# A change to a kernel

A Trainium2 kernel in raw Bass. Each change is traced through the code before it is run; then its result is given, and at the end why.

## The inputs

From the reference program:

~~~python
kernel_name = 'mk_gps_d2_gnn_r16_2d9c27'
~~~

The reference program's inputs, by name, type and shape:

~~~text
x: float32 [625, 1024]
src: int32 [20625]
dst: int32 [20625]
edge_type_8: int32 [20625]
L0_gnn_weight: float32 [8, 1024, 1024]
L0_gnn_root: float32 [1024, 1024]
L0_gnn_bias: float32 [1024]
L0_gnn_w_gate: float32 [2048, 1024]
L0_gnn_b_gate: float32 [1024]
L0_mix_W_qkv: float32 [3072, 1024]
L0_mix_b_qkv: float32 [3072]
L0_mix_W_proj: float32 [1024, 1024]
L0_mix_b_proj: float32 [1024]
L0_mix_proj_mat: float32 [64, 64]
L0_ffn_ln_g: float32 [1024]
L0_ffn_ln_b: float32 [1024]
L0_ffn_w1: float32 [256, 1024]
L0_ffn_w2: float32 [1024, 256]
L1_gnn_W: float32 [1024, 1024]
L1_gnn_b: float32 [1024]
L1_mix_Wq: float32 [1024, 1024]
L1_mix_bq: float32 [1024]
L1_mix_Wk: float32 [1024, 1024]
L1_mix_bk: float32 [1024]
L1_mix_Wv: float32 [1024, 1024]
L1_mix_bv: float32 [1024]
L1_mix_Wo: float32 [1024, 1024]
L1_mix_bo: float32 [1024]
L1_mix_P: float32 [64, 64]
L1_ffn_Wg_s: float32 [128, 1024]
L1_ffn_Wu_s: float32 [128, 1024]
L1_ffn_Wd_s: float32 [1024, 128]
L1_ffn_Wg: float32 [8, 128, 1024]
L1_ffn_Wu: float32 [8, 128, 1024]
L1_ffn_Wd: float32 [8, 1024, 128]
L1_ffn_Wr: float32 [8, 1024]
L1_ffn_rb: float32 [8]
~~~

## The kernel

This version passes the check below. Parts that the changes do not touch are left out, as marked.

~~~python
import numpy as np
import concourse.bass as bass
from concourse import mybir
from concourse.alu_op_type import AluOpType as ALU
F32 = mybir.dt.float32
F32R = mybir.dt.float32r
F16 = mybir.dt.float16
BF16 = mybir.dt.bfloat16
I32 = mybir.dt.int32
I16 = mybir.dt.int16
ACT = mybir.ActivationFunctionType
AX = mybir.AxisListType
NODES, D = 625, 1024
P, T = 125, 5
KT = D // 128
REL = 8
EDGES, EC = 20625, 165
NBUCKET = REL * T
GROUP = 256
NGROUP = (EDGES + NBUCKET * (GROUP - 1)) // GROUP
NCHUNK = 2 * NGROUP
HEADS2 = 8
NEXP = 8
HID = 128
FFN0 = 256
NP2 = 626
C1, C2 = 500, 125
H0, H1 = 313, 312
G_PRE0 = 10
G_PROJ = 2
G_REL = 2 * REL
G_GATE = 2
G_PRE1 = 8
G_UP = 4
C_TAIL = 4 + 2 * (NEXP + 1)
NSTREAM = KT * (G_PRE0 + G_PROJ + G_REL + G_GATE + G_PRE1 + G_PROJ + G_UP) + C_TAIL
NST = 4
NSL = 8
B_PRE0, B_PROJ0, B_PRE1, B_PROJ1, NBIAS = 0, 10, 12, 20, 22
def build(nc, a, out):
    PE, DVE, ALE, POOL, SP = nc.tensor, nc.vector, nc.scalar, nc.gpsimd, nc.sync
    sems = {}
    def S(name):
        if name not in sems:
            sems[name] = nc.alloc_semaphore(name)
        return sems[name]
    place = [nc.sbuf_base + (-nc.sbuf_base) % 64]
    def region(size):
        o = place[0]
        place[0] += size + (-size) % 64
        assert place[0] <= nc.sbuf_usable_end, place[0]
        return o
    def at(name, shape, dt, offset):
        return nc.alloc_sbuf_tensor_at(name, shape, dt, offset=offset)
    R_STREAM = region(NST * 2048 + 2 * NSL * 2048)
    R_XT = region(2 * KT * NP2 * 4)
    R_A = region(50176)
    R_XN = region(2 * T * D * 2)
    R_NAT = region(T * D * 4)
    R_RING = region(T * 2048)
    R_EXTRA = region(20480)
    R_CONST = region(6144)
    R_SMALL = region(1536)
    w_stage = at("w_stage", [128, NST, 512], F32, R_STREAM)
    w_hi = at("w_hi", [128, NSL, 512], F32R, R_STREAM + NST * 2048)
    w_lo = at("w_lo", [128, NSL, 512], F32R, R_STREAM + NST * 2048 + NSL * 2048)
    xt_hi = at("xt_hi", [128, KT, NP2], F32R, R_XT)
    xt_lo = at("xt_lo", [128, KT, NP2], F32R, R_XT + KT * NP2 * 4)
    xn_hi = at("xn_hi", [P, T, D], F16, R_XN)
    xn_lo = at("xn_lo", [P, T, D], F16, R_XN + T * D * 2)
    nat = at("nat", [P, T, D], F32, R_NAT)
    ring = at("ring", [P, T, 512], F32, R_RING)
    ps = nc.alloc_psum_tensor("ps", [128, 8, 512], F32)
    cpl = [R_CONST]
    def const(name, shape, dt):
        o = cpl[0]
        n = int(np.prod(shape[1:])) * mybir.dt.size(dt)
        cpl[0] += n + (-n) % 32
        assert cpl[0] <= R_CONST + 6144
        return at(name, shape, dt, o)
    ident = const("ident", [128, 128], F32)
    ident16 = const("ident16", [128, 128], BF16)
    iota_i = const("iota_i", [128, NP2], I16)
    iota16 = const("iota16", [128, NP2], F16)
    iota1_16 = const("iota1_16", [128, NP2], F16)
    ones16 = const("ones16", [128, 128], F16)
    ones = const("ones", [128, 128], F32)
    zero = const("zero", [128, 1], F32)
    ltri = const("ltri", [128, 128], F32)
    spl = [R_SMALL]
    def small(name, shape, dt):
        o = spl[0]
        n = int(np.prod(shape[1:])) * mybir.dt.size(dt)
        spl[0] += n + (-n) % 32
        assert spl[0] <= R_SMALL + 1536, name
        return at(name, shape, dt, o)
    stats = small("stats", [P, T, 2, 6], F32)
    mv = small("mv", [P, T, 2], F32)
    va = small("va", [P, T], F32)
    rs = small("rs", [P, T], F32)
    t5 = small("t5", [P, T], F32)
    dis = small("dis", [P, T], F32)
    flag = small("flag", [128, 1], F32)
    flag_i = small("flag_i", [128, 1], I32)
    gam = small("gam", [128, 2], F32)
    rgam = small("rgam", [128, 2], F32)
    qcur = small("qcur", [128, 1], I32)
    qbit = small("qbit", [128, 1], I32)
    qcand = small("qcand", [128, 1], I32)
    qcnt = small("qcnt", [128, 1], F32)
    qok = small("qok", [128, 1], I32)
    qs = small("qs", [128, 1], F32)
    qrs = small("qrs", [128, 1], F32)
    pre = nc.dram_tensor("pre", [G_PRE0, T, P, 512], F32, kind="Internal").ap()
    x1p = nc.dram_tensor("x1p", [P, T * D], F32, kind="Internal").ap()
    c_dram = nc.dram_tensor("c_dram", [P, T * NODES], F32, kind="Internal").ap()
    lanes = {"pe": PE, "dve": DVE, "act": ALE}
    phase_no = [0]
    def meet():
        phase_no[0] += 1
        for n, e in lanes.items():
            e.drain().then_inc(S("ph_" + n), 1)
        for n, e in lanes.items():
            for o in lanes:
                if o != n:
                    e.wait_ge(S("ph_" + o), phase_no[0])
    seq = {}
    def nxt(name, by=1):
        seq[name] = seq.get(name, 0) + by
        return seq[name]
    def sig(ins, name):
        ins.then_inc(S(name), 1)
        return (name, nxt(name))
    def dma(dst, src, name, eng=None):
        (eng or ALE).dma_start(dst, src).then_inc(S(name), 16)
        return (name, nxt(name, 16))
    def dma_after(mark, dst, src, name):
        ALE.wait_ge(S(mark[0]), mark[1])
        return dma(dst, src, name)
    def wait(eng, *marks):
        for name, v in marks:
            eng.wait_ge(S(name), v)
    stream = a["stream"]
    def load_chunk(c, q):
        SP.wait_ge(S("split_done"), c + 1)
        SP.dma_start(w_stage[:, q % NST, :],
                     stream[bass.ds(c, 1)].rearrange("a p f -> p (a f)")).then_inc(S(f"landed{q % NST}"), 16)
    nloop = NSTREAM // NSL
    with SP.Fori(0, nloop) as i:
        for q in range(NSL):
            load_chunk(i * NSL + q, q)
    for q in range(NSTREAM - nloop * NSL):
        load_chunk(nloop * NSL + q, q)
    POOL.iota(iota_i[:], pattern=[[1, NP2]], base=0, channel_multiplier=0)
    POOL.memset(ident[:], 0.0)
    POOL.memset(ones[:], 1.0)
    POOL.memset(zero[:], 0.0)
    POOL.drain()
    POOL.affine_select(out=ident[:], in_=ident[:], compare_op=ALU.not_equal, fill=1.0, base=0,
                       pattern=[[-1, 128]], channel_multiplier=1)
    POOL.affine_select(out=ltri[:], in_=ones[:], compare_op=ALU.is_gt, fill=0.0, base=0,
                       pattern=[[1, 128]], channel_multiplier=-1)
    POOL.drain().then_inc(S("consts"), 1)
    POOL.sem_inc(S("split_done"), NST)
    def split_chunk(c, q, turn):
        POOL.wait_ge(S(f"landed{q % NST}"), 16 * turn)
        POOL.wait_ge(S("w_used"), c + 1)
        POOL.tensor_tensor(w_hi[:, q, :], w_stage[:, q % NST, :], zero[:].to_broadcast([128, 512]),
                           ALU.add).then_inc(S("hi_done"), 1)
        POOL.wait_ge(S("hi_done"), c + 1)
        POOL.tensor_tensor(w_lo[:, q, :], w_stage[:, q % NST, :], w_hi[:, q, :].bitcast(F32),
                           ALU.subtract).then_inc(S("split_done"), 1)
    with POOL.Fori(0, nloop) as i:
        for q in range(NSL):
            split_chunk(i * NSL + q, q, 2 * i + q // NST + 1)
    for q in range(NSTREAM - nloop * NSL):
        split_chunk(nloop * NSL + q, q, 2 * nloop + q // NST + 1)
    PE.sem_inc(S("w_used"), NSL)
    DVE.wait_ge(S("consts"), 1)
    DVE.tensor_copy(iota16[:], iota_i[:])
    DVE.tensor_scalar(iota1_16[:], iota_i[:], 1.0, None, ALU.add)
    DVE.tensor_copy(ident16[:], ident[:])
    DVE.memset(ones16[:], 1.0)
    done = {"chunks": 0, "groups": 0}
    DVE.sem_inc(S("bank_free"), T)
    def ln(src, dst):
        for m in range(T):
            for h in range(2):
                DVE.bn_stats(stats[:, m, h, :], src[:, m, h * 512:(h + 1) * 512])
        DVE.drain()
        for m in range(T):
            DVE.bn_aggr(mv[:, m, :], stats[:, m, :, :])
        DVE.drain()
        DVE.tensor_scalar(va[:], mv[:, :, 1], 1e-5, None, ALU.add)
        mk = sig(DVE.drain(), "dve_step")
        wait(ALE, mk)
        mk = sig(ALE.activation(t5[:], va[:], ACT.Sqrt), "act_step")
        wait(DVE, mk)
        newton_rsqrt()
        for m in range(T):
            DVE.tensor_scalar(dst[:, m, :], src[:, m, :], mv[:, m, 0:1], rs[:, m:m + 1],
                              ALU.subtract, ALU.mult)
        DVE.drain()
    def newton_rsqrt():
        DVE.reciprocal(rs[:], t5[:])
        DVE.drain()
        DVE.tensor_tensor(t5[:], rs[:], rs[:], ALU.mult)
        DVE.drain()
        DVE.tensor_tensor(t5[:], t5[:], va[:], ALU.mult)
        DVE.drain()
        DVE.tensor_scalar(t5[:], t5[:], -0.5, 1.5, ALU.mult, ALU.add)
        DVE.drain()
        DVE.tensor_tensor(rs[:], rs[:], t5[:], ALU.mult)
        DVE.drain()
    def transpose_split(src, width, nk, hi, lo):
        free = []
        for k in range(nk):
            b = 2 * (k % 4)
            if k >= 4:
                wait(PE, free[k - 4])
            for m in range(T):
                dst = ps[0:width, b, m * P:(m + 1) * P] if m < 4 else ps[0:width, b + 1, 0:P]
                t_ = PE.transpose(dst, src[:, m, k * width:(k + 1) * width], ident[0:P, 0:P])
            mk = sig(t_, "tr_full")
            wait(ALE, mk)
            ALE.activation(hi[0:width, k, 0:C1], ps[0:width, b, 0:C1], ACT.Copy)
            mk = sig(ALE.activation(hi[0:width, k, C1:NODES], ps[0:width, b + 1, 0:C2], ACT.Copy), "tr_hi")
            wait(DVE, mk)
            DVE.tensor_tensor(lo[0:width, k, 0:C1], ps[0:width, b, 0:C1],
                              hi[0:width, k, 0:C1].bitcast(F32), ALU.subtract)
            free.append(sig(DVE.tensor_tensor(lo[0:width, k, C1:NODES], ps[0:width, b + 1, 0:C2],
                                              hi[0:width, k, C1:NODES].bitcast(F32), ALU.subtract), "tr_lo"))
    def three(dst, l_hi, l_lo, r_hi, r_lo, first, last):
        PE.matmul(dst, l_hi, r_hi, start=first, stop=False)
        PE.matmul(dst, l_hi, r_lo, start=False, stop=False)
        return PE.matmul(dst, l_lo, r_hi, start=False, stop=last)
    def dense_pe(g, c0, g0, extra_wait=None, between=None):
        for k in range(KT):
            if extra_wait:
                extra_wait(k)
            PE.wait_ge(S("split_done"), NST + c0 + g * KT + k + 1)
            for m in range(T):
                if k == 0:
                    PE.wait_ge(S("bank_free"), (g + g0) * T + m + 1)
                last = three(ps[0:P, m, :], xt_hi[:, k, m * P:(m + 1) * P], xt_lo[:, k, m * P:(m + 1) * P],
                             w_hi[:, k, :], w_lo[:, k, :], k == 0, k == KT - 1)
                if m == T - 1:
                    last.then_inc(S("w_used"), 1)
                elif k == KT - 1:
                    last.then_inc(S("bank_full"), 1)
            if between:
                between(k)
    def wait_bank(eng, g, m, c0, g0):
        if m < T - 1:
            eng.wait_ge(S("bank_full"), (g + g0) * (T - 1) + m + 1)
        else:
            eng.wait_ge(S("w_used"), NSL + c0 + (g + 1) * KT)
    def dense_to_pre(groups, bias0, side=None):
        c0, g0 = done["chunks"], done["groups"]
        tag = f"pre{g0}"
        bias_t = at("bias_" + tag, [P, 512], F32, R_EXTRA)
        for m in range(T):
            ALE.sem_inc(S(f"st{tag}_{m}"), 16)
        with ALE.Fori(0, groups) as g:
            ALE.wait_ge(S("bank_free"), (g + g0) * T + T)
            ALE.dma_start(bias_t[:], a["bias"][bass.ds(g + bias0, 1), :].to_broadcast([P, 512])).then_inc(S("b" + tag), 16)
# ... lines 267 to 269 left out
        def evacuate(g):
            DVE.wait_ge(S("b" + tag), 16 * g + 16)
            for m in range(T):
                wait_bank(DVE, g, m, c0, g0)
                DVE.wait_ge(S(f"st{tag}_{m}"), 16 * g + 16)
                DVE.tensor_tensor(ring[:, m, :], ps[0:P, m, :], bias_t[:], ALU.add).then_inc(S("bank_free"), 1)
        if side is None:
            with PE.Fori(0, groups) as g:
                dense_pe(g, c0, g0)
            with DVE.Fori(0, groups) as g:
                evacuate(g)
        else:
            side(lambda g, between=None: dense_pe(g, c0, g0, between=between), evacuate)
        for m in range(T):
            ALE.wait_ge(S(f"st{tag}_{m}"), 16 * groups + 16)
# ... lines 285 to 308 left out
    def attention(layer, group0, pmt):
        tag = f"at{layer}_"
        o = [R_XT]
        def tmp(name, shape, dt=F32):
            n = int(np.prod(shape[1:])) * 4
            p_ = o[0]
            o[0] += n + (-n) % 64
            assert o[0] <= R_XT + 2 * KT * NP2 * 4
            return at(tag + name, shape, dt, p_)
        qk = [tmp(f"qk{i}", [P, 2, T, 128]) for i in range(2)]
        vx = [tmp(f"vx{i}", [P, T, 130]) for i in range(2)]
# ... lines 320 to 332 left out
        mk = sig(DVE.drain(), "dve_step")
# ... lines 334 to 338 left out
        def load(h):
            b = h % 2
            if h >= 2:
                wait(ALE, freed[h - 2])
            for i, dst in enumerate((qk[b][:, 0], qk[b][:, 1], vx[b][:, :, 0:128])):
                g = group0 + 2 * i + h // 4
                c = (h % 4) * 128
                loads[h] = dma(dst, pre[g, :, :, c:c + 128].rearrange("t p f -> p t f"), tag + f"ld{b}")
        load(0)
        for h in range(HEADS2):
# ... lines 349 to 352 left out
            for i in range(2):
                for m in range(T):
                    dst = ps[:, 2 * i, m * P:(m + 1) * P] if m < 4 else ps[:, 2 * i + 1, 0:P]
                    t_ = PE.transpose(dst, qk[b][:, i, m, :], ident[0:P, 0:P])
                mk = sig(t_, tag + "pe")
                eng = (DVE, ALE)[i]
                wait(eng, mk)
                sc = scale if layer else 1.0
                if i == 0:
                    DVE.tensor_scalar(qt[:, 0, 0:C1], ps[:, 0, 0:C1], sc, None, ALU.mult)
                    mq = sig(DVE.tensor_scalar(qt[:, 0, C1:NODES], ps[:, 1, 0:C2], sc, None, ALU.mult), tag + "dve")
                else:
                    ALE.activation(qt[:, 1, 0:C1], ps[:, 2, 0:C1], ACT.Copy, scale=sc)
                    mkk = sig(ALE.activation(qt[:, 1, C1:NODES], ps[:, 3, 0:C2], ACT.Copy, scale=sc), tag + "act")
            wait(PE, mq, mkk, mk_bd)
            for i in range(2):
                for m in range(T):
                    dst = ps[0:P, 4 + i, m * 128:(m + 1) * 128] if m < 4 else ps[0:P, 6, i * 128:(i + 1) * 128]
                    t_ = PE.matmul(dst, qt[:, i, m * P:(m + 1) * P], bd[:], start=True, stop=True)
            mk = sig(t_, tag + "pe")
            wait(DVE, mk)
            fview = ft[:].rearrange("p i t f -> p (i t) f")
            if layer:
# ... lines 376 to 378 left out
                mf = sig(DVE.tensor_scalar(ft[:, :, 4, :], ps[0:P, 6, 0:256].rearrange("p (i f) -> p i f", i=2), 0.0, 1e-6,
                                           ALU.max, ALU.add), tag + "dve")
            else:
                for i in range(2):
                    DVE.tensor_reduce(mx[:, i, 0:8], ps[0:P, 4 + i, :].rearrange("p (t f) -> p t f", f=64), AX.X, ALU.max)
                DVE.tensor_reduce(mx[:, :, 8:10], ps[0:P, 6, 0:256].rearrange("p (i t f) -> p i t f", i=2, f=64), AX.X, ALU.max)
                DVE.drain()
                for i in range(2):
                    DVE.tensor_tensor(ft[:, i, 0:4, :].rearrange("p t (s f) -> p (t s) f", s=2),
                                      ps[0:P, 4 + i, :].rearrange("p (t f) -> p t f", f=64),
                                      mx[:, i, 0:8].unsqueeze(2).to_broadcast([P, 8, 64]), ALU.subtract)
                mf = sig(DVE.tensor_tensor(ft[:, :, 4, :].rearrange("p i (s f) -> p i s f", s=2),
                                           ps[0:P, 6, 0:256].rearrange("p (i s f) -> p i s f", i=2, f=64),
                                           mx[:, :, 8:10].unsqueeze(3).to_broadcast([P, 2, 2, 64]), ALU.subtract),
                         tag + "dve")
                wait(ALE, mf)
                mf = sig(ALE.activation(fview, fview, ACT.Exp, scale=scale, bias=eps_t[:]), tag + "act")
            wait(PE, mf)
            for m in range(T):
                dst = ps[:, 0, m * P:(m + 1) * P] if m < 4 else ps[:, 1, 0:P]
                t_ = PE.transpose(dst, ft[:, 0, m, :], ident[0:P, 0:P])
            mk = sig(t_, tag + "pe")
            wait(ALE, mk)
            ALE.activation(qft[:, 0:C1], ps[:, 0, 0:C1], ACT.Copy)
            mq = sig(ALE.activation(qft[:, C1:NODES], ps[:, 1, 0:C2], ACT.Copy), tag + "act")
            for m in range(T):
                t_ = PE.matmul(ps[:, 7, 0:130], ft[:, 1, m, :], vx[b][:, m, :], start=(m == 0), stop=(m == T - 1))
# ... lines 406 to 414 left out
            for m in range(T):
                t_ = PE.matmul(ps[0:P, 2 + m // 3, 130 * (m % 3):130 * (m % 3) + 130], qft[:, m * P:(m + 1) * P], kv[:],
                               start=True, stop=True)
            mk = sig(t_, tag + "pe")
            wait(DVE, mk)
# ... lines 420 to 432 left out
    mk = dma(nat[:], a["x"].rearrange("(t p) d -> p t d", p=P), "ld_x")
# ... lines 434 to 436 left out
    DVE.drain()
    DVE.tensor_tensor(xn_lo[:], nat[:], xn_hi[:], ALU.subtract)
    meet()
    transpose_split(nat, 128, KT, xt_hi, xt_lo)
    meet()
    adj = at("adj", [P, T, NBUCKET * P], I16, R_A)
    o_ = [R_A, R_EXTRA + 2048]
    def tmp(name, shape, dt, w=0):
        n = int(np.prod(shape[1:])) * mybir.dt.size(dt)
        p_ = o_[w]
        o_[w] += n + (-n) % 32
        assert o_[w] <= (R_A + 50176, R_EXTRA + 20480)[w], name
        return at(name, shape, dt, p_)
    scan = tmp("scan", [P, NBUCKET, EC], F32)
    key_hot = tmp("key_hot", [P, NBUCKET, EC], BF16)
    ed_src, ed_dst, ed_typ, e_posi, e_tmpi = (tmp(n, [P, EC], I32) for n in ("ed_src", "ed_dst", "ed_typ", "e_posi", "e_tmpi"))
    e_tile, e_key, e_pos = (tmp(n, [P, EC], F32) for n in ("e_tile", "e_key", "e_pos"))
    b_tot, b_beg, b_off = (tmp(n, [P, NBUCKET], F32) for n in ("b_tot", "b_beg", "b_off"))
    b_grp, b_cum = (tmp(n, [128, NBUCKET], F32) for n in ("b_grp", "b_cum"))
    b_grpi = tmp("b_grpi", [128, NBUCKET], I32)
    gcol = tmp("gcol", [1, NGROUP], F32)
    gb = at("gb", [1, NGROUP, NBUCKET], F32, R_A)
    e_src1, e_dl1, e_lo, e_hi = (tmp(n, [P, EC], F32, 1) for n in ("e_src1", "e_dl1", "e_lo", "e_hi"))
    goff = tmp("goff", [1, NGROUP], I32, 1)
    hot_lo = [tmp(f"hot_lo{i}", [P, 128], F16, 1) for i in range(4)]
    hot_hi = [tmp(f"hot_hi{i}", [P, 2, NCHUNK], F16, 1) for i in range(4)]
# ... lines 463 to 466 left out
    def bucket_counts():
        wait(DVE, mk_edges)
        DVE.tensor_scalar(e_tile[:], ed_dst[:], float(P), None, ALU.is_ge)
        DVE.tensor_scalar(e_src1[:], ed_src[:], 1.0, None, ALU.add)
        DVE.drain()
        for j in range(2, T):
            DVE.tensor_scalar(e_key[:], ed_dst[:], float(j * P), None, ALU.is_ge)
            DVE.drain()
            DVE.tensor_tensor(e_tile[:], e_tile[:], e_key[:], ALU.add)
            DVE.drain()
        DVE.tensor_scalar(e_dl1[:], e_tile[:], -float(P), 1.0, ALU.mult, ALU.add)
        DVE.tensor_scalar(e_key[:], ed_typ[:], float(T), None, ALU.mult)
        DVE.drain()
        DVE.tensor_tensor(e_dl1[:], e_dl1[:], ed_dst[:], ALU.add)
        DVE.tensor_tensor(e_key[:], e_key[:], e_tile[:], ALU.add)
        DVE.drain()
        DVE.tensor_tensor(key_hot[:], e_key[:].unsqueeze(1).to_broadcast([P, NBUCKET, EC]),
                          iota16[0:P, 0:NBUCKET].unsqueeze(2).to_broadcast([P, NBUCKET, EC]), ALU.is_equal)
        DVE.drain()
        kh = key_hot[:].rearrange("p b c -> p (b c)")
# ... lines 487 to 490 left out
        DVE.drain()
        DVE.tensor_tensor(b_tot[:], scan[:, :, EC - 1], b_beg[:], ALU.subtract)
        return sig(DVE.drain(), "dve_step")
    def bucket_sums(mk):
        wait(PE, mk)
        PE.matmul(ps[0:P, 6, 0:NBUCKET], ltri[0:P, 0:P], b_tot[:], start=True, stop=True)
        return sig(PE.matmul(ps[:, 7, 0:NBUCKET], ones[0:P, :], b_tot[:], start=True, stop=True), "pe_step")
    def positions(mk):
        wait(DVE, mk)
# ... lines 500 to 508 left out
        DVE.drain()
        DVE.tensor_tensor(b_cum[:], b_cum[:], b_grp[:], ALU.subtract)
        DVE.drain()
        DVE.tensor_scalar(b_off[:], b_cum[0:P, :], float(GROUP), -1.0, ALU.mult, ALU.add)
        DVE.drain()
        DVE.tensor_tensor(b_off[:], b_off[:], ps[0:P, 6, 0:NBUCKET], ALU.add)
        DVE.drain()
        DVE.tensor_tensor(b_off[:], b_off[:], b_beg[:], ALU.subtract)
        DVE.drain()
        DVE.tensor_tensor(scan[:], scan[:], b_off[:].unsqueeze(2).to_broadcast([P, NBUCKET, EC]), ALU.add)
# ... lines 519 to 524 left out
        DVE.drain()
        DVE.tensor_scalar(e_tmpi[:], e_posi[:], 7, None, ALU.logical_shift_right)
        DVE.drain()
        DVE.tensor_copy(e_hi[:], e_tmpi[:])
# ... lines 529 to 536 left out
        DVE.drain()
        DVE.tensor_scalar(goff[:], gcol[:], float(P), -float(P), ALU.mult, ALU.add)
        DVE.drain()
        DVE.memset(adj[:], 0)
        DVE.drain()
    def scatter_dve(c, j):
        DVE.wait_ge(S("sc_pe"), c + 1)
        DVE.tensor_scalar(hot_lo[j][:], iota16[0:P, 0:128], e_lo[:, bass.ds(c, 1)], None, ALU.is_equal)
        DVE.tensor_scalar(hot_hi[j][:, 0, :], iota16[0:P, 0:NCHUNK], e_hi[:, bass.ds(c, 1)],
                          e_src1[:, bass.ds(c, 1)], ALU.is_equal, ALU.mult)
        DVE.tensor_scalar(hot_hi[j][:, 1, :], iota16[0:P, 0:NCHUNK], e_hi[:, bass.ds(c, 1)],
                          e_dl1[:, bass.ds(c, 1)], ALU.is_equal, ALU.mult).then_inc(S("sc_dve"), 1)
    def scatter_pe(c, j, last=False):
        PE.wait_ge(S("sc_dve"), c + 1)
        PE.matmul(slot_ps, hot_lo[j][:], hot_hi[j][:].rearrange("p a c -> p (a c)"), start=False,
                  stop=last).then_inc(S("sc_pe"), 1)
    def group_banks(gg):
        return ps[0:P, 5 + gg, 0:C1], ps[0:P, 7, 128 * gg:128 * gg + P]
    def hist_dve_hot(g, gg):
        for j in range(2):
            q = 2 * gg + j
            c = g * 2 + j
            DVE.wait_ge(S("hi_pe"), c + 1)
            DVE.tensor_scalar(hot_s[q][:], iota1_16[:, 0:NODES], slot[:, 0, bass.ds(c, 1)], None, ALU.is_equal)
            DVE.tensor_scalar(hot_d[q][:], iota1_16[:, 0:P], slot[:, 1, bass.ds(c, 1)], None,
                              ALU.is_equal).then_inc(S("hi_dve"), 1)
    def hist_dve_add(g, gg):
        off = DVE.value_load(goff[0:1, bass.ds(g, 1)], min_val=0, max_val=(NBUCKET - 1) * P)
        DVE.wait_ge(S("hi_pe"), 4 + 2 * g + 2)
        DVE.wait_ge(S("hi_add"), 4 + 2 * g)
        b4, b1 = group_banks(gg)
        a1 = adj[:, 4, bass.ds(off, P)]
        DVE.tensor_tensor(a1, a1, b1, ALU.add).then_inc(S("hi_add"), 1)
        a0 = adj[:, 0:4, bass.ds(off, P)]
        DVE.tensor_tensor(a0, a0, b4.rearrange("p (t d) -> p t d", t=4), ALU.add).then_inc(S("hi_add"), 1)
    def hist_pe(g, gg):
        b4, b1 = group_banks(gg)
        for j in range(2):
# ... lines 575 to 578 left out
            for m in range(4):
                PE.matmul(b4[:, m * P:(m + 1) * P], hot_s[q][:, m * P:(m + 1) * P], hot_d[q][:],
                          start=(j == 0 and m == 0), stop=(j == 1), skip_group_check=True)
        PE.wait_ge(S("hi_add"), 2 * g + 3)
        for j in range(2):
            q = 2 * gg + j
            PE.matmul(b1, hot_s[q][:, 4 * P:5 * P], hot_d[q][:], start=(j == 0), stop=(j == 1),
                      skip_group_check=True).then_inc(S("hi_pe"), 1)
    def beside(dense, evacuate):
        dense(0)
        mk = bucket_counts()
        mk = bucket_sums(mk)
# ... lines 591 to 598 left out
        mk = sig(DVE.drain(), "dve_step")
        wait(PE, mk)
        PE.matmul(slot_ps, zero16, hot_s[1][0:P, 0:2 * NCHUNK], start=True, stop=False)
        g_sc = 5
        with PE.Fori(0, g_sc) as i:
            dense(i + 2, lambda k: [scatter_pe(i * 32 + k * 4 + j, j) for j in range(4)])
        with DVE.Fori(0, g_sc) as i:
            for k in range(KT):
                for j in range(4):
# ... lines 608 to 619 left out
        def hist_step(fn, i, k):
            for n in range(per):
                fn(i * per * KT + k * per + n, (k * per + n) % 2)
        with PE.Fori(0, 3) as i:
            dense(i + 7, lambda k: hist_step(hist_pe, i, k))
        with DVE.Fori(0, 3) as i:
            for n in range(per * KT):
                hist_dve_hot(i * per * KT + n, n % 2)
# ... lines 628 to 637 left out
    transpose_split(nat, 128, KT, xt_hi, xt_lo)
    x_res = at("x_res", [P, T, D], F32, R_EXTRA)
    mk = dma(x_res[:], a["x"].rearrange("(t p) d -> p t d", p=P), "ld_x2")
    meet()
# ... lines 642 to 644 left out
    mk = dma(x1p[:], x_res[:].rearrange("p t d -> p (t d)"), "st_x1p")
    wait(ALE, mk)
    for g in range(2):
        mk = dma(nat[:, :, g * 512:(g + 1) * 512], pre[g].rearrange("t p f -> p t f"), "ld_u")
    meet()
    wait(DVE, mk)
    a_hi = at("a_hi", [P, T, NODES], F16, R_EXTRA)
    a_lo = at("a_lo", [P, T, NODES], F16, R_EXTRA + 6272)
    rcnt = at("rcnt", [128, NP2], F32, R_EXTRA + 2 * 6272)
    mtmp = [at(f"mtmp{i}", [128, H0], F32, R_EXTRA + 2 * 6272 + 2560 + i * 1280) for i in range(4)]
    halves = ((0, H0), (H0, H1))
    c0, g0 = done["chunks"], done["groups"]
# ... lines 657 to 659 left out
    PE.sem_inc(S("ag_full"), 1)
    with PE.Fori(0, REL) as r:
        PE.wait_ge(S("a_ready"), r + 1)
        for i in range(18):
# ... lines 664 to 675 left out
            def agg(x16, a16, t, first, last):
                return PE.matmul(dst, x16[:, t, k * 128:(k + 1) * 128], a16[:, t, h0:h0 + hn], start=first, stop=last)
            for t in range(T):
                agg(xn_hi, a_hi, t, t == 0, False)
            with PE.If(many):
                for t in range(T):
                    agg(xn_hi, a_lo, t, False, False)
# ... lines 683 to 686 left out
        for gg in range(2):
            def mean_ready(k):
                if gg == 0:
                    PE.wait_ge(S("mt_ready"), 1 + r * 16 + 2 * k + 2)
            dense_pe(r * 2 + gg, c0, g0, mean_ready)
    with ALE.Fori(0, REL) as r:
        for i in range(2, 18):
            h0, hn = halves[i % 2]
            j = i - 2
            ALE.wait_ge(S("ag_scaled"), r * 16 + j + 1)
            ALE.activation(xt_hi[:, j // 2, h0:h0 + hn], mtmp[j % 4][:, 0:hn], ACT.Copy).then_inc(S("mt_hi"), 1)
    with DVE.Fori(0, REL) as r:
        DVE.wait_ge(S("ag_full"), r * 18 + 1)
        DVE.tensor_copy(a_hi[:], adj[:, :, bass.ds(r * NODES, NODES)]).then_inc(S("a_hi"), 1)
        DVE.wait_ge(S("a_hi"), r + 1)
        DVE.tensor_tensor(a_lo[:], adj[:, :, bass.ds(r * NODES, NODES)], a_hi[:], ALU.subtract).then_inc(S("a_ready"), 1)
        for i in range(2):
            h0, hn = halves[i]
# ... lines 705 to 709 left out
        def low(j):
            h0, hn = halves[j % 2]
            DVE.wait_ge(S("mt_hi"), r * 16 + j + 1)
            DVE.tensor_tensor(xt_lo[:, j // 2, h0:h0 + hn], mtmp[j % 4][:, 0:hn],
                              xt_hi[:, j // 2, h0:h0 + hn].bitcast(F32), ALU.subtract).then_inc(S("mt_ready"), 1)
        for j in range(16):
            i = j + 2
            h0, hn = halves[i % 2]
            DVE.wait_ge(S("ag_full"), r * 18 + i + 2)
            if j >= 4:
                DVE.wait_ge(S("mt_ready"), 1 + r * 16 + j - 3)
            else:
                DVE.wait_ge(S("mt_ready"), 1 + r * 16)
            DVE.tensor_tensor(mtmp[j % 4][:, 0:hn], ps[:, 5 + i % 3, 0:hn], rcnt[:, h0:h0 + hn],
# ... lines 724 to 737 left out
    meet()
    c_all = at("c_all", [P, T, NODES], F32, R_EXTRA)
    DVE.tensor_reduce(c_all[:], adj[:].rearrange("p t (r d) -> p t d r", r=REL), AX.X, ALU.add)
    DVE.drain()
    DVE.tensor_reduce(va[:], c_all[:], AX.X, ALU.add)
    DVE.drain()
    DVE.tensor_scalar(va[:], va[:], 1.0, None, ALU.add)
    mk = sig(DVE.drain(), "dve_step")
    mc = dma_after(mk, c_dram[:], c_all[:].rearrange("p t d -> p (t d)"), "st_c")
    mk = sig(ALE.activation(t5[:], va[:], ACT.Sqrt), "act_step")
    wait(DVE, mk)
    newton_rsqrt()
    DVE.tensor_copy(dis[:], rs[:])
    wait(ALE, mc)
    meet()
    transpose_split(nat, 128, KT, xt_hi, xt_lo)
    z = at("z", [P, T, D], F32, R_A)
    x1 = at("x1", [P, T, D], F32, R_A + T * D * 4)
    for g in range(2):
        mk = dma(z[:, :, g * 512:(g + 1) * 512], pre[2 + g].rearrange("t p f -> p t f"), "ld_z")
    mx1 = dma(x1[:].rearrange("p t d -> p (t d)"), x1p[:], "ld_x1")
    meet()
    for m in range(T):
        ALE.activation(nat[:, m, :], nat[:, m, :], ACT.Tanh)
    wait(DVE, mk)
    dense_add(z, None, "gate")
    meet()
    wait(DVE, mx1)
    xnf = at("xnf", [P, T, D], F32, R_EXTRA)
    for m in range(T):
        DVE.tensor_tensor(xnf[:, m, :], xn_hi[:, m, :], xn_lo[:, m, :], ALU.add)
    DVE.drain()
    for m in range(T):
        DVE.tensor_tensor(nat[:, m, :], nat[:, m, :], xnf[:, m, :], ALU.subtract)
        DVE.tensor_tensor(x1[:, m, :], x1[:, m, :], xnf[:, m, :], ALU.add)
    DVE.drain()
    for m in range(T):
        DVE.tensor_tensor(z[:, m, :], z[:, m, :], nat[:, m, :], ALU.mult)
    DVE.drain()
    for m in range(T):
        DVE.tensor_tensor(x1[:, m, :], x1[:, m, :], z[:, m, :], ALU.add)
    DVE.drain()
    w1 = at("w1", [128, KT, FFN0], F32, R_XT)
    w2 = at("w2", [128, FFN0 // 128, D], F32, R_XT + 8192)
    w1q = at("w1q", [128, KT, FFN0], BF16, R_XT + 16384)
    w2q = at("w2q", [128, FFN0 // 128, D], BF16, R_XT + 20480)
    wt_ = at("wt_", [128, 2048], F32, R_XT + 24576)
    gsum = small("gsum", [128, 2], F32)
    meet()
    mk = dma(w1[:], a["w1t"], "ld_w12")
    mk = dma(w2[:], a["w2t"], "ld_w12")
    wait(DVE, mk)
    for i, w in enumerate((w1, w2)):
        DVE.tensor_reduce(gsum[:, i:i + 1], w[:].rearrange("p k f -> p (k f)"), AX.X, ALU.add, apply_absolute_value=True)
    mk = sig(DVE.drain(), "dve_step")
    wait(PE, mk)
    mk = sig(PE.matmul(ps[:, 0, 0:2], ones[:], gsum[:], start=True, stop=True), "pe_step")
    wait(DVE, mk)
    DVE.tensor_scalar(gam[:], ps[:, 0, 0:2], 1.0 / (FFN0 * D), 1e-5, ALU.mult, ALU.add)
    DVE.drain()
    DVE.reciprocal(rgam[:], gam[:])
    DVE.drain()
    MAGIC = 1.5 * 2.0 ** 23
    for i, (w, wq) in enumerate(((w1, w1q), (w2, w2q))):
        DVE.tensor_scalar(wt_[:], w[:].rearrange("p k f -> p (k f)"), rgam[:, i:i + 1], 1.0, ALU.mult, ALU.min)
        DVE.drain()
        DVE.tensor_scalar(wt_[:], wt_[:], -1.0, MAGIC, ALU.max, ALU.add)
        DVE.drain()
        DVE.tensor_scalar(wq[:].rearrange("p k f -> p (k f)"), wt_[:], MAGIC, None, ALU.subtract)
        DVE.drain()
    def quantise(h, width, rank, hq, scratch):
        hf = h[:].rearrange("p t d -> p (t d)")
        sf = scratch[:].rearrange("p t d -> p (t d)")
        mk = sig(DVE.drain(), "dve_step")
        wait(ALE, mk)
        mk = sig(ALE.activation(sf, hf, ACT.Abs), "act_step")
        DVE.memset(qcur[:], 0)
        DVE.memset(qbit[:], 1 << 30)
        cmp_ = at(f"cmp{width}", [P, T * width], BF16, R_EXTRA)
        cntp = small(f"cntp{width}", [P, 1], F32)
        wait(DVE, mk)
        DVE.drain()
        tag = f"q{width}"
        with PE.Fori(0, 31) as i:
            PE.wait_ge(S(tag + "_cnt"), i + 1)
            PE.matmul(ps[:, 0, 0:1], ones[0:P, :], cntp[:], start=True, stop=True).then_inc(S(tag + "_sum"), 1)
        with DVE.Fori(0, 31) as i:
            DVE.tensor_tensor(qcand[:], qcur[:], qbit[:], ALU.bitwise_or)
            DVE.drain()
            DVE.tensor_scalar(cmp_[:], sf, qcand[0:P, :].bitcast(F32), None, ALU.is_ge, ALU.add,
                              accum_out=cntp[:])
            DVE.drain().then_inc(S(tag + "_cnt"), 1)
            DVE.wait_ge(S(tag + "_sum"), i + 1)
            DVE.tensor_scalar(qok[:], ps[:, 0, 0:1], float(rank), None, ALU.is_ge)
            DVE.tensor_scalar(qbit[:], qbit[:], 1, None, ALU.logical_shift_right)
            DVE.drain()
            DVE.copy_predicated(qcur[:], qok[:], qcand[:])
            DVE.drain()
        DVE.tensor_scalar(qs[:], qcur[:].bitcast(F32), 1e-5, None, ALU.max)
        DVE.drain()
        DVE.tensor_scalar(qrs[:], qs[:], 1.0 / 127.0, None, ALU.mult)
        DVE.reciprocal(qs[:], qs[:])
        DVE.drain()
        DVE.tensor_scalar(qs[:], qs[:], 127.0, None, ALU.mult)
        DVE.drain()
        DVE.tensor_scalar(sf, hf, qs[0:P, :], 127.0, ALU.mult, ALU.min)
        DVE.drain()
        DVE.tensor_scalar(sf, sf, -128.0, MAGIC, ALU.max, ALU.add)
        DVE.drain()
        DVE.tensor_scalar(hq[:].rearrange("p t d -> p (t d)"), sf, MAGIC, None, ALU.subtract)
        DVE.drain()
    ps16 = ps[:].bitcast(BF16)
    def transpose16(src, nk, dst):
        free = []
        for k in range(nk):
            b = k % 4
            if k >= 4:
                wait(PE, free[k - 4])
            for m in range(T):
                t_ = PE.transpose(ps16[:, b, m * 128:m * 128 + P], src[:, m, k * 128:(k + 1) * 128], ident16[0:P, 0:P])
            mk = sig(t_, "tr_full")
            wait(DVE, mk)
            free.append(sig(DVE.tensor_copy(dst[:, k, :].rearrange("p (t n) -> p t n", t=T),
                                            ps16[:, b, 0:T * 128].rearrange("p (t n) -> p t n", t=T)[:, :, 0:P]), "tr_lo"))
    lng = at("lng", [P, D], F32, R_RING)
    lnb = at("lnb", [P, D], F32, R_RING + 4096)
    mk = dma(lng[:], a["ln_g"].to_broadcast([P, D]), "ld_ln")
    mk = dma(lnb[:], a["ln_b"].to_broadcast([P, D]), "ld_ln")
    ln(x1, nat)
    ln(nat, nat)
    wait(DVE, mk)
    for m in range(T):
        DVE.tensor_tensor(nat[:, m, :], nat[:, m, :], lng[:], ALU.mult)
    DVE.drain()
    for m in range(T):
        DVE.tensor_tensor(nat[:, m, :], nat[:, m, :], lnb[:], ALU.add)
    habs = at("habs", [P, T, D], F32, R_XN)
    hq = at("hq", [P, T, D], BF16, R_EXTRA + 10240)
    hqt = at("hqt", [128, KT, NODES], BF16, R_A)
    quantise(nat, D, 3201, hq, habs)
    meet()
    transpose16(hq, KT, hqt)
    meet()
    for m in range(T):
        for k in range(KT):
            t_ = PE.matmul(ps[0:P, m, 0:FFN0], hqt[:, k, m * P:(m + 1) * P], w1q[:, k, :], start=(k == 0), stop=(k == KT - 1))
    mk = sig(t_, "pe_step")
    gl = at("gl", [P, T, FFN0], F32, R_NAT)
    gabs = at("gabs", [P, T, FFN0], F32, R_NAT + 5120)
    glq = at("glq", [P, T, FFN0], BF16, R_EXTRA + 10240)
    glt = at("glt", [128, FFN0 // 128, NODES], BF16, R_A)
    DVE.tensor_tensor(qrs[:], qrs[:], gam[:, 0:1], ALU.mult)
    DVE.drain()
    wait(DVE, mk)
    mk = sig(DVE.tensor_scalar(gl[:], ps[0:P, 0:T, 0:FFN0], qrs[0:P, :], None, ALU.mult), "dve_step")
    wait(ALE, mk)
    mk = sig(ALE.activation(gl[:], gl[:], ACT.Gelu), "act_step")
    wait(DVE, mk)
    meet()
    quantise(gl, FFN0, 801, glq, gabs)
    meet()
    transpose16(glq, FFN0 // 128, glt)
    meet()
    DVE.tensor_tensor(qrs[:], qrs[:], gam[:, 1:2], ALU.mult)
    DVE.drain()
    free = []
    for n in range(2 * T):
        m, h = n // 2, n % 2
        if n >= 8:
# ... lines 907 to 910 left out
        mk = sig(t_, "pe_step")
        wait(DVE, mk)
        o = x1[:, m, h * 512:(h + 1) * 512]
        free.append(sig(DVE.scalar_tensor_tensor(o, ps[0:P, n % 8, :], qrs[0:P, :], o, ALU.mult, ALU.add), "dve_step"))
# ... lines 915 to 925 left out
    hp_hi = at("hp_hi", [P, T, D], F32R, R_XN)
    hp_lo = at("hp_lo", [P, T, D], F32R, R_EXTRA)
    mc = dma(c_nat[:].rearrange("p t d -> p (t d)"), c_dram[:], "ld_c")
    for g in range(2):
        mk = dma(nat[:, :, g * 512:(g + 1) * 512], pre[g].rearrange("t p f -> p t f"), "ld_h")
# ... lines 931 to 937 left out
    DVE.drain()
    DVE.tensor_tensor(hp_lo[:], nat[:], hp_hi[:].bitcast(F32), ALU.subtract)
    meet()
    free = []
# ... lines 942 to 948 left out
        mk = sig(t_, "pe_step")
        wait(DVE, mk)
        o = nat[:, m, h * 512:(h + 1) * 512]
        free.append(sig(DVE.tensor_tensor(o, ps[0:P, n % 8, :], o, ALU.add), "dve_step"))
# ... lines 953 to 975 left out
    mk = dma(wr[:], a["wrt"], "ld_wr")
    mk = dma(rb[:], a["rb"].to_broadcast([P, NEXP]), "ld_wr")
    wait(DVE, mk)
    DVE.tensor_copy(wr_hi[:], wr[:])
    DVE.drain()
    DVE.tensor_tensor(wr_lo[:], wr[:], wr_hi[:].bitcast(F32), ALU.subtract)
    meet()
    for m in range(T):
# ... lines 984 to 986 left out
    mk = sig(t_, "pe_step")
# ... lines 988 to 990 left out
    mk = sig(DVE.drain(), "dve_step")
    wait(ALE, mk)
    mk = sig(ALE.activation(pr[:], pr[:], ACT.Sigmoid), "act_step")
    wait(DVE, mk)
    pj = pr[:].unsqueeze(2).to_broadcast([P, T, NEXP, NEXP])
    pe_ = pr[:].unsqueeze(3).to_broadcast([P, T, NEXP, NEXP])
    DVE.tensor_tensor(gt[:], pj, pe_, ALU.is_gt)
    DVE.tensor_tensor(eq[:], pj, pe_, ALU.is_equal)
    low = at("low", [P, NEXP, NEXP], F32, R_RING + 1536 + 2560)
    DVE.memset(low[:], 0.0)
# ... lines 1001 to 1016 left out
    c0, g0 = done["chunks"], done["groups"]
    with PE.Fori(0, G_UP) as g:
        dense_pe(g, c0, g0)
    n_sil = 0
    for g in range(G_UP + 1):
        experts = 2 if g < G_UP else 1
        if g == G_UP:
            for c in range(4):
# ... lines 1025 to 1037 left out
        for m in range(T):
            s_ = sil[n_sil % 4]
            blocks = ps[0:P, m, 0:256 * experts].rearrange("p (e w h) -> p e w h", w=2, h=HID)
            for eng in (ALE, DVE):
                if m < T - 1:
                    eng.wait_ge(S("bank_full"), (g + g0) * (T - 1) + m + 1)
                else:
                    eng.wait_ge(S("w_used"), NSL + c0 + (g * KT + KT if g < G_UP else g * KT + 4))
            if n_sil >= 4:
                ALE.wait_ge(S("sil_used"), n_sil - 3)
            mk = sig(ALE.activation(s_[:, 0:experts, :], blocks[:, :, 0, :], ACT.Silu), "sil_done")
            wait(DVE, mk)
            if experts == 2:
                for j in range(2):
                    e = 2 * g + j
                    t_ = DVE.scalar_tensor_tensor(hid[:, m, e * HID:(e + 1) * HID], s_[:, j, :], cw[:, m, e:e + 1],
                                                  blocks[:, j, 1, :], ALU.mult, ALU.mult)
            else:
                t_ = DVE.tensor_tensor(hid[:, m, NEXP * HID:], s_[:, 0, :], blocks[:, 0, 1, :], ALU.mult)
            t_.then_inc(S("bank_free"), 1)
# ... lines 1058 to 1069 left out
    for h in range(2):
# ... lines 1071 to 1083 left out
        for m in range(T):
            if m < T - 1:
                DVE.wait_ge(S("bank_full"), (h + g0) * (T - 1) + m + 1)
            else:
                DVE.wait_ge(S("w_used"), NSL + c0 + (h + 1) * (NEXP + 1))
            o = x1[:, m, h * 512:(h + 1) * 512]
# ... lines 1090 to 1093 left out
def kernel(**inputs):
# ... lines 1095 to 1097 left out
    def chunks(wt):
        n = wt.shape[1] // 512
        return wt.reshape(KT, 128, n, 512).transpose(2, 0, 1, 3).reshape(n * KT, 128, 512)
# ... lines 1101 to 1123 left out
    for k, x in arrays.items():
        feed["in_" + k] = np.ascontiguousarray(x)
        aps[k] = nc.dram_tensor("in_" + k, x.shape, mybir.dt.from_np(x.dtype), kind="ExternalInput").ap()
    out = nc.dram_tensor("out_x", [NODES, D], F32, kind="ExternalOutput").ap()
# ... lines 1128 to 1131 left out
~~~

## The check

Each version is built for the chip and then run in the instruction-level simulator with its race detector on. The run must end, and the outputs must be finite and agree with the reference within bounds. A version can fail by a data race, a semaphore race, a deadlock, NaN or inf, wrong values, a read of memory that it has not written, or a refusal by the build. The simulator fills memory that was never written with NaN and refuses most reads of bytes that still belong to an earlier tile. The race detector takes semaphore waits and drains, with what follows from them, as order. Queue order serves between TensorE's matmuls and transposes, except in the row-tile case below; on another engine it does not order a compute instruction's write after an earlier compute instruction's read, whatever the distance. It also counts as data races, when nothing orders them, two engines on one PSUM bank and 32-partition quadrant, reads included; two matmuls from different row tiles of one tiling mode into one bank and quadrant; and two Pool instructions in which different Q7 cores both read or both write the same 16 partitions, the cores being counted from each operand's start partition. A wait on an engine's compute instruction covers its earlier compute instructions. Most reads of SBUF or PSUM bytes last written under another tensor's name are refused, padding included.

## Change 1, to the kernel above

~~~diff
--- before.py
+++ after.py
@@ -8,6 +8,7 @@
 BF16 = mybir.dt.bfloat16
 I32 = mybir.dt.int32
 I16 = mybir.dt.int16
+U16 = mybir.dt.uint16
 ACT = mybir.ActivationFunctionType
 AX = mybir.AxisListType
 NODES, D = 625, 1024
@@ -85,6 +86,7 @@
     iota1_16 = const("iota1_16", [128, NP2], F16)
     ones16 = const("ones16", [128, 128], F16)
     ones = const("ones", [128, 128], F32)
+    ones_b = const("ones_b", [128, 1], BF16)
     zero = const("zero", [128, 1], F32)
     ltri = const("ltri", [128, 128], F32)
     spl = [R_SMALL]
@@ -105,10 +107,9 @@
     gam = small("gam", [128, 2], F32)
     rgam = small("rgam", [128, 2], F32)
     qcur = small("qcur", [128, 1], I32)
-    qbit = small("qbit", [128, 1], I32)
     qcand = small("qcand", [128, 1], I32)
-    qcnt = small("qcnt", [128, 1], F32)
-    qok = small("qok", [128, 1], I32)
+    q_rank, q_cand, q_step, q_half, q_took, q_top, q_part = (
+        small(n, [128, 1], F32) for n in ("q_rank", "q_cand", "q_step", "q_half", "q_took", "q_top", "q_part"))
     qs = small("qs", [128, 1], F32)
     qrs = small("qrs", [128, 1], F32)
     pre = nc.dram_tensor("pre", [G_PRE0, T, P, 512], F32, kind="Internal").ap()
@@ -181,6 +182,7 @@
     DVE.tensor_scalar(iota1_16[:], iota_i[:], 1.0, None, ALU.add)
     DVE.tensor_copy(ident16[:], ident[:])
     DVE.memset(ones16[:], 1.0)
+    DVE.memset(ones_b[:], 1.0)
     done = {"chunks": 0, "groups": 0}
     DVE.sem_inc(S("bank_free"), T)
     def ln(src, dst):
@@ -806,33 +808,76 @@
         DVE.tensor_scalar(wq[:].rearrange("p k f -> p (k f)"), wt_[:], MAGIC, None, ALU.subtract)
         DVE.drain()
     def quantise(h, width, rank, hq, scratch):
+        n = T * width
+        tag = f"q{width}"
         hf = h[:].rearrange("p t d -> p (t d)")
         sf = scratch[:].rearrange("p t d -> p (t d)")
+        key_hi = at(tag + "_hi", [P, n], I16, R_A)
+        key_lo = at(tag + "_lo", [P, n], U16, R_A + 10240)
+        mask = at(tag + "_mask", [P, n], BF16, R_EXTRA)
+        pieces = 4 if n > 4 * 1024 else 2
+        pn = n // pieces
+        halves_of = lambda dt: sf.bitcast(dt).rearrange("p (n two) -> p n two", two=2)
         mk = sig(DVE.drain(), "dve_step")
         wait(ALE, mk)
         mk = sig(ALE.activation(sf, hf, ACT.Abs), "act_step")
-        DVE.memset(qcur[:], 0)
-        DVE.memset(qbit[:], 1 << 30)
-        cmp_ = at(f"cmp{width}", [P, T * width], BF16, R_EXTRA)
-        cntp = small(f"cntp{width}", [P, 1], F32)
+        mk_lo = sig(ALE.activation(key_lo[:], halves_of(U16)[:, :, 0], ACT.Copy), "act_step")
+        DVE.memset(q_rank[:], float(rank))
         wait(DVE, mk)
-        DVE.drain()
-        tag = f"q{width}"
-        with PE.Fori(0, 31) as i:
-            PE.wait_ge(S(tag + "_cnt"), i + 1)
-            PE.matmul(ps[:, 0, 0:1], ones[0:P, :], cntp[:], start=True, stop=True).then_inc(S(tag + "_sum"), 1)
-        with DVE.Fori(0, 31) as i:
-            DVE.tensor_tensor(qcand[:], qcur[:], qbit[:], ALU.bitwise_or)
+        DVE.tensor_copy(key_hi[:], halves_of(I16)[:, :, 1])
+        DVE.drain()
+        def count_pe(i):
+            for c in range(n // 128):
+                if c % (pn // 128) == 0:
+                    PE.wait_ge(S(tag + "_mask"), i * pieces + c // (pn // 128) + 1)
+                t_ = PE.matmul(ps[:, 0, 0:1], mask[:, c * 128:(c + 1) * 128], ones_b[0:P, :], start=(c == 0),
+                               stop=(c == n // 128 - 1))
+            t_.then_inc(S(tag + "_part"), 1)
+            PE.wait_ge(S(tag + "_copied"), i + 1)
+            PE.matmul(ps[:, 1, 0:1], ones[:], q_part[:], start=True, stop=True).then_inc(S(tag + "_count"), 1)
+        def count_dve(i, keys):
+            for j in range(pieces):
+                DVE.tensor_scalar(mask[:, j * pn:(j + 1) * pn], keys[:, j * pn:(j + 1) * pn], q_cand[0:P, :], None,
+                                  ALU.is_ge).then_inc(S(tag + "_mask"), 1)
+            DVE.wait_ge(S(tag + "_part"), i + 1)
+            DVE.tensor_copy(q_part[:], ps[:, 0, 0:1]).then_inc(S(tag + "_copied"), 1)
+            DVE.wait_ge(S(tag + "_count"), i + 1)
+        def bisect(keys, i0, bits):
+            DVE.memset(q_cand[:], 2.0 ** (bits - 1))
+            DVE.memset(q_step[:], 2.0 ** (bits - 1))
+            DVE.memset(q_half[:], -(2.0 ** (bits - 2)))
             DVE.drain()
-            DVE.tensor_scalar(cmp_[:], sf, qcand[0:P, :].bitcast(F32), None, ALU.is_ge, ALU.add,
-                              accum_out=cntp[:])
-            DVE.drain().then_inc(S(tag + "_cnt"), 1)
-            DVE.wait_ge(S(tag + "_sum"), i + 1)
-            DVE.tensor_scalar(qok[:], ps[:, 0, 0:1], float(rank), None, ALU.is_ge)
-            DVE.tensor_scalar(qbit[:], qbit[:], 1, None, ALU.logical_shift_right)
+            with DVE.Fori(0, bits) as i:
+                count_dve(i + i0, keys)
+                DVE.tensor_scalar(q_took[:], ps[:, 1, 0:1], q_rank[:], q_step[:], ALU.is_ge, ALU.mult)
+                DVE.drain()
+                DVE.scalar_tensor_tensor(q_cand[:], q_took[:], q_half[:], q_cand[:], ALU.add, ALU.add)
+                DVE.tensor_scalar(q_step[:], q_step[:], 0.5, None, ALU.mult)
+                DVE.drain()
+                DVE.tensor_scalar(q_half[:], q_step[:], -0.5, None, ALU.mult)
             DVE.drain()
-            DVE.copy_predicated(qcur[:], qok[:], qcand[:])
+            DVE.tensor_scalar(q_cand[:], q_cand[:], -0.5, None, ALU.add)
             DVE.drain()
+        with PE.Fori(0, 15 + 1 + 16) as i:
+            count_pe(i)
+        bisect(key_hi, 0, 15)
+        DVE.tensor_copy(q_top[:], q_cand[:])
+        DVE.drain()
+        DVE.tensor_scalar(q_cand[:], q_cand[:], 1.0, None, ALU.add)
+        DVE.drain()
+        count_dve(15, key_hi)
+        DVE.tensor_tensor(q_rank[:], q_rank[:], ps[:, 1, 0:1], ALU.subtract)
+        wait(DVE, mk_lo)
+        DVE.scalar_tensor_tensor(key_lo[:], key_hi[:], q_top[0:P, :], key_lo[:], ALU.is_equal, ALU.mult)
+        DVE.drain()
+        bisect(key_lo, 16, 16)
+        DVE.tensor_copy(qcur[:], q_top[:])
+        DVE.tensor_copy(qcand[:], q_cand[:])
+        DVE.drain()
+        DVE.tensor_scalar(qcur[:], qcur[:], 16, None, ALU.logical_shift_left)
+        DVE.drain()
+        DVE.tensor_tensor(qcur[:], qcur[:], qcand[:], ALU.bitwise_or)
+        DVE.drain()
         DVE.tensor_scalar(qs[:], qcur[:].bitcast(F32), 1e-5, None, ALU.max)
         DVE.drain()
         DVE.tensor_scalar(qrs[:], qs[:], 1.0 / 127.0, None, ALU.mult)
~~~

### Trace

1. Hunks in order.
 - `U16` alias is added.
 - `ones_b` [128,1] BF16 is added in the const region.
 - `qbit`, `qcnt`, `qok` leave the small region and seven [128,1] F32 tensors enter.
 - DVE gains a memset of `ones_b`.
 - `quantise` is rewritten. `key_hi` and `key_lo` go in R_A, `mask` in R_EXTRA. Semaphores are `_mask`, `_part`, `_copied`, `_count` per width, and PSUM banks are 0 and 1. ScalarE gains a second activation, PE a loop of 32 trips, and DVE loops of 15 and 16 with one single count between them.

2. Const space is within 5 KiB, so in bytes: ident 512, ident16 256, three iotas at 1280 = 3840, ones16 256, ones 512, ones_b 32, zero 32, ltri 512. The total is 5952 against 6144. Small space: stats 256, mv 64, four [P,T] at 32 = 128, flag, flag_i, gam, rgam 128, qcur and qcand 64, seven new 224, qs and qrs 64, gsum 32. The total is 960 of 1536 for the printed names. Both fit.

3. Do the new tensors overlap live data? For width 1024, n = 5120 and `key_hi` takes R_A+0..10240, `key_lo` R_A+10240..20480. `x1` starts at R_A + T*D*4 = R_A+20480, so it is untouched. `z` lies below and was last read in `x1 += z`, followed by `DVE.drain()` and meet(). `mask` is R_EXTRA+0..10240 and `hq` starts at +10240. For width 256, `key_hi` covers 2560 bytes of the former `hqt`, whose matmul readers precede a `meet()`. Each new name is written before it is read under that name. `scratch` is read through a bitcast of its own tensor. Space and names close.

4. Matmul operands: `mask[:, c*128:(c+1)*128]` is [125,128] BF16 and `ones_b[0:P,:]` is [125,1] BF16, giving `ps[:,0,0:1]` on 128 partitions. At n = 5120 there are 40 chunks and pn = 1280, so PE waits at c = 0, 10, 20, 30. At n = 1280 there are 10 chunks, pn = 640, with waits at c = 0 and 5. The second matmul is F32 by F32 over 128 rows and yields the total on every partition. Sums stay at or below 640000, exact in fp32.

5. Semaphores over trips, with pieces = 4. Trip 0: DVE raises `_mask` to 4, PE waits 1, 2, 3, 4 and raises `_part` to 1. DVE waits 1 and copies, `_copied` becomes 1. PE waits 1, `_count` becomes 1, DVE waits 1. Trip 15 is `count_dve(15, key_hi)`: `_mask` 61..64, the others 16. Trip 31 (i = 15 with i0 = 16): `_mask` 125..128, the others 32. PE has 15+1+16 = 32 trips, equal to DVE's count. There is no deadlock, and each semaphore has one incrementing engine.

6. Can a next trip overwrite what is still being read? `mask` is rewritten only after `_count`, which follows all PE reads of that trip. Bank 0 is written after the new `_mask`, issued after DVE's `q_part` copy, and that increment covers earlier DVE instructions. Bank 1 is read by the `q_took` line, and PE writes it next only after the following `_copied`. `q_part` is rewritten after `_part` of the next trip, behind the earlier `_count`. These pairs are ordered, bank conflicts included.

7. DVE's small registers: `q_took` is followed by a drain, then `q_cand` and `q_step` are written, then another drain, then `q_half` is written. The next read of `q_half` comes after a `_count` wait whose chain passes through the later `_copied` increment, covering it. The `q_rank` subtraction is covered by the drain after the three memsets in `bisect`. The `q_cand` memset follows mask readers already covered by `_count`.

8. Arithmetic, 15 bits: the candidate starts at 16384, step 16384, half -8192. Taken gives 24576; not taken gives 8192. The next half is -4096. At the last trip the step is 1 and half -0.5, so the candidate ends at answer + 0.5, and the added -0.5 restores it. The keys are upper halves of absolute values, hence 0..32767 as I16. The count at top+1 is subtracted from the rank, and the low search uses `(key_hi == top) * key_lo`. Masked zeros never reach a candidate of at least 1. `top << 16 | low` rebuilds the bit pattern; every value is below 2^24. The values are right provided the keys are.

9. Who orders the keys' source? DVE issues `wait(DVE, mk)` before `DVE.tensor_copy(key_hi[:], halves_of(I16)[:, :, 1])`, then a drain, so `key_hi` is sound. DVE also waits for `mk_lo` before its in-place update of `key_lo`, and thus before `sf` is rewritten.

10. On ScalarE itself the lines are:
 `mk = sig(ALE.activation(sf, hf, ACT.Abs), "act_step")`
 `mk_lo = sig(ALE.activation(key_lo[:], halves_of(U16)[:, :, 0], ACT.Copy), "act_step")`
 The first writes all 20480 bytes per partition of `sf`; the second reads the low two bytes of every word of `sf`. Does anything stand between them? `sig` only attaches an increment. `wait(ALE, mk)` above them takes the earlier `dve_step` mark, and the new `mk` is awaited only by DVE. There is no `ALE.drain()`.

11. Does ScalarE's queue order cover this read after write? The Trainium skill's Vector engine page (VectorE: DVE Perf Modes) says a same-engine read after write needs a semaphore or separation, and reports stale reads on adjacent instructions, a ScalarE accumulator output consumed by the next op among them. The skill's ScalarE page also gives back-to-back ACTIVATEs as overlapping by about 93 ns. The check takes waits and drains as order and reserves queue order for TensorE. The two instructions are adjacent, so distance cannot help. This pair is unordered, on both calls of `quantise`.

12. Remaining places: the replaced block's `wait(DVE, mk)` stays. The final `qcur`/`qcand` conversions have drains between dependent steps. `key_lo` written by ScalarE over old `z` bytes is ordered by the `dve_step` wait. Nothing further appears.

13. Weighing: space, shapes, counts and arithmetic close. The one open pair is the ScalarE write of `sf` by Abs and its read by the Copy into `key_lo`. It is unordered on every schedule and is met in the first `quantise`, before any output is compared. The forecast is a data race on `habs`, reported between two adjacent ScalarE instructions.

Verdict before the run: it fails with a data race (chance of passing: 8 in 100).

### Result

The version failed with a data race.

~~~text
RaceCondition: Single-core race (core 0)
READ(habs_8559) without proper synchronization with prior op WRITE(habs_8559) which is Activation instruction #329, but this READ is only synchronized with Activation instructions through #328.
Prior Instruction I-8567 : ACT Activation wait:S[dve_step]>=9 out=[dt.float32@habs_8559_set:[[5120, 125], [1, 5120]]] in=[dt.float32@nat_56_set:[[5120, 125], [1, 5120]], 0, 1, 0] func=ActivationFunctionType.Abs  update:S[act_step]++1
Current Instruction I-8568 : ACT Activation out=[dt.uint16@q1024_lo_8563_set:[[5120, 125], [1, 5120]]] in=[dt.uint16@habs_8559_set:[[10240, 125], [2, 5120]], 0, 1, 0] func=ActivationFunctionType.Copy  update:S[act_step]++1
~~~

## Trying a fix

Steps 10 and 11 found it: I-8567, the Abs, is Activation #329 writing habs_8559, and I-8568, the Copy into q1024_lo_8563, is ordered only through #328. A repair must make ScalarE itself wait for the Abs's act_step increment before the Copy.

~~~diff
--- before.py
+++ after.py
@@ -822,4 +822,5 @@
         wait(ALE, mk)
         mk = sig(ALE.activation(sf, hf, ACT.Abs), "act_step")
+        wait(ALE, mk)
         mk_lo = sig(ALE.activation(key_lo[:], halves_of(U16)[:, :, 0], ACT.Copy), "act_step")
         DVE.memset(q_rank[:], float(rank))
~~~

The mark in mk is the Abs's own act_step count, so the Copy starts only once `sf` is complete, in both calls of quantise. The increment comes from an earlier ScalarE instruction, so no deadlock arises, and no count or byte of space changes. The Copy's increment is now ordered after the one counted. What remains is a fault that the first hid, in the new counting loops or the 16-bit conversions; recounting them shows none. Chance of passing: 88 in 100.

The patched version passed the check.

The run confirms that `wait(ALE, mk)` closes the race and that no second fault hid behind it in the simulator; the patched version was not run on a chip. The patch cures the fault and gives up only the freedom of the Copy to overlap the Abs. "A repair must make ScalarE itself wait" for the increment is too strong: the check also takes a drain as order, so an `ALE.drain()` between the two would serve.

## Why change 1 failed

The deciding rule is the check's statement that waits and drains give order, with queue order serving between TensorE instructions. In the passing kernel the one Abs on ScalarE had its reader on DVE, behind `wait(DVE, mk)`.

Harm on a chip is not run and not settled. The Trainium skill's Vector engine page (VectorE: DVE Perf Modes) reports stale same-engine reads for a ScalarE accumulator output used as the next `scale`, and for a tile's tail on VectorE. Neither case is this pair, in which ScalarE reads a whole tile in the order in which the writer wrote it.

The trace in hindsight. The forecast was right, and steps 10 and 11 decided it. Two side remarks are false, and the verdict rests on neither. Step 2 opens with const space "within 5 KiB", but its own total of 5952 bytes is above 5120; the limit that holds is 6144. Step 8 says that every value is below 2^24, which holds for the keys, candidates and counts but not for the shifted `top` or the rebuilt bit pattern; those are made with a shift and an OR, which work on bits. Recounted: const space 5952 of 6144, printed small space 960 of 1536, `_mask` 61..64 at trip 15 and 125..128 at trip 31, sums up to 640000. The patched version settles the closed doubts on space, bank order, semaphores, register order and bisection arithmetic for the simulator. No verdict step leaned on left-out lines or a guess.

To carry over. When an instruction on any engine but TensorE reads what an earlier one on the same engine writes, look for a drain between the two on that engine, or a wait there that covers the write. A wait by VectorE on the writer's mark does not order ScalarE, unless ScalarE in turn waits for something that VectorE does after it.
